# A change to a kernel

A Trainium2 kernel in raw Bass. Each change is traced through the code before it is run; then its result is given, and at the end why.

## The inputs

From the reference program:

~~~python
kernel_name = 'mk_macaron_d1_jaxref_r8_7181f5'
~~~

The reference program's inputs, by name, type and shape:

~~~text
L0_attn_x: float32 [8, 512, 128]
L0_attn_W_q: float32 [128, 128]
L0_attn_W_k: float32 [128, 128]
L0_attn_W_v: float32 [128, 128]
L0_attn_W_o: float32 [128, 128]
L0_ffn_ln1_g: float32 [128]
L0_ffn_ln1_b: float32 [128]
L0_ffn_Wqkv: float32 [128, 384]
L0_ffn_bqkv: float32 [384]
L0_ffn_Wo: float32 [128, 128]
L0_ffn_bo: float32 [128]
L0_ffn_ln2_g: float32 [128]
L0_ffn_ln2_b: float32 [128]
L0_ffn_gate_w: float32 [128, 8]
L0_ffn_W1: float32 [8, 128, 512]
L0_ffn_b1: float32 [8, 512]
L0_ffn_W2: float32 [8, 512, 128]
L0_ffn_b2: float32 [8, 128]
L0_ffn_rW1: float32 [128, 512]
L0_ffn_rb1: float32 [512]
L0_ffn_rW2: float32 [512, 128]
L0_ffn_rb2: float32 [128]
L0_ffn_coef_w: float32 [128, 2]
L0_ffn_coef_b: float32 [2]
~~~

## The kernel

This version passes the check below. Parts that the changes do not touch are left out, as marked.

~~~python
from contextlib import ExitStack
import concourse.bass as bass
from concourse import mybir
F32 = mybir.dt.float32
BF16 = mybir.dt.bfloat16
ALU = mybir.AluOpType
ACT = mybir.ActivationFunctionType
AX = mybir.AxisListType
P = 128
BATCH, SEQ, D = 8, 512, 128
HEADS, DH = 16, 8
TOKENS = BATCH * SEQ
TILES = TOKENS // P
TPB = SEQ // P
EXPERTS, FFN = 8, 512
FC = FFN // P
PARTS = 3
EPS = 1e-5
SCALE = float(DH) ** -0.5
Q_SLOTS = [(0, 3), (0, 2), (0, 1)]
K_SLOTS = [0, 0, 0, 1, 1, 2]
SLOT_ROWS = DH * len(K_SLOTS)
MAX_ROW = 96
VW = 2 * DH
HALF = HEADS // 2
def guard_first(r):
    return not (isinstance(r, int) and r <= 1)
def bcast_free(ap, n):
    return ap.unsqueeze(2).to_broadcast([ap.shape[0], ap.shape[1], n])
class Core:
    def __init__(self, nc, ctx, args):
        def sb(name, shape, dt=F32):
            return ctx.enter_context(nc.sbuf_tensor(name, shape, dt))
# ... lines 34 to 36 left out
        self.x_feat = sb("x_feat", [P, TOKENS])
        self.q_stack = [sb(f"q_stack{i}", [P, HEADS, SEQ], BF16) for i in range(2)]
        self.k_stack = [sb(f"k_stack{i}", [P, HEADS, SEQ], BF16) for i in range(2)]
        self.ident = sb("ident", [P, P])
# ... lines 41 to 53 left out
        def dram(name, shape, dt):
            return nc.dram_tensor(name, shape, dt).ap()
        self.sems = []
        self.q_dram = dram("q_dram", [BATCH, HEADS, PARTS, DH, SEQ], BF16)
        self.k_dram = dram("k_dram", [BATCH, HEADS, PARTS, DH, SEQ], BF16)
        self.v_dram = dram("v_dram", [BATCH, P, TPB * HEADS * VW], F32)
        self.o_dram = dram("o_dram", [P, TPB * SEQ], F32)
    def sem(self, name):
        self.sems.append(self.nc.alloc_semaphore(name))
        return self.sems[-1]
    def end_layer(self):
# ... lines 65 to 67 left out
def setup(k):
    nc, a = k.nc, k.a
    with ExitStack() as ctx:
        loaded = k.sem("loaded")
# ... lines 72 to 84 left out
        def _(sp):
            for dst, src in loads:
                sp.dma_start(dst, src).then_inc(loaded, 16)
            sp.wait_ge(zeroed, 3)
            sp.dma_start(k.gate_b[:, EXPERTS:], a["coef_b"]).then_inc(loaded, 16)
            sp.wait_ge(loaded, 16 * (len(loads) + 1))
        @block.gpsimd
        def _(pool):
            pool.memset(k.ident[:], 0.0).then_inc(filled, 1)
            pool.wait_ge(filled, 1)
            pool.affine_select(out=k.ident[:], in_=k.ident[:], compare_op=ALU.not_equal, fill=1.0,
                               base=0, pattern=[[-1, P]], channel_multiplier=1).then_inc(filled, 1)
            pool.wait_ge(filled, 2)
        @block.vector
        def _(dve):
            dve.memset(k.ones_row[:], 1.0).then_inc(zeroed, 1)
            for e in range(EXPERTS):
                last = dve.memset(k.rank[:, e:e + 1], float(EXPERTS - e))
            last.then_inc(zeroed, 1)
            dve.memset(k.gate_b[:], 0.0).then_inc(zeroed, 1)
            for t in (*k.q_stack, *k.k_stack):
                dve.memset(t[:], 0.0).then_inc(zeroed, 1)
            dve.wait_ge(zeroed, 7)
            for t in k.k_stack:
                dve.memset(t[MAX_ROW:MAX_ROW + PARTS, :, :], 1.0).then_inc(zeroed, 1)
            dve.wait_ge(zeroed, 9)
def layernorm(k, src, dst, name):
    nc = k.nc
    C = 4
    TC = TILES // C
    with ExitStack() as ctx:
        def sb(n, shape):
            return ctx.enter_context(nc.sbuf_tensor(f"{name}_{n}", shape, F32))
# ... lines 118 to 124 left out
        def _(act):
            for c in range(C):
                act.wait_ge(centered, c + 1)
                if c >= 2:
                    act.wait_ge(summed, c - 1)
                act.activation(square[:, c % 2], dst[:, c * TC:(c + 1) * TC, :],
                               ACT.Square).then_inc(squared, 1)
            act.wait_ge(summed, C + 1)
            act.activation(sd[:], var[:], ACT.Sqrt).then_inc(rooted, 1)
        @block.vector
        def _(dve):
            n = 0
            for c in range(C):
                dve.tensor_reduce(total[:, c * TC:(c + 1) * TC], src[:, c * TC:(c + 1) * TC, :],
                                  AX.X, ALU.add).then_inc(done, 1)
            n += C
            dve.wait_ge(done, n)
            dve.tensor_scalar(total[:], total[:], -1.0 / D, None, ALU.mult).then_inc(done, 1)
            n += 1
            dve.wait_ge(done, n)
# ... lines 145 to 152 left out
            dve.wait_ge(summed, C)
            dve.tensor_scalar(var[:], var[:], 1.0 / D, EPS, ALU.mult, ALU.add).then_inc(summed, 1)
            dve.wait_ge(summed, C + 1)
            dve.wait_ge(rooted, 1)
            dve.reciprocal(r[:], sd[:]).then_inc(done, 1)
            for out, x0, x1 in ((t, r, r), (t, t, var)):
                n += 1
                dve.wait_ge(done, n)
                dve.tensor_tensor(out[:], x0[:], x1[:], ALU.mult).then_inc(done, 1)
            n += 1
            dve.wait_ge(done, n)
            dve.tensor_scalar(t[:], t[:], -0.5, 1.5, ALU.mult, ALU.add).then_inc(done, 1)
            n += 1
            dve.wait_ge(done, n)
            dve.tensor_tensor(r[:], r[:], t[:], ALU.mult).then_inc(done, 1)
            n += 1
            dve.wait_ge(done, n)
            dve.wait_ge(centered, C)
            for c in range(C):
                s = slice(c * TC, (c + 1) * TC)
                dve.tensor_tensor(dst[:, s, :], dst[:, s, :], bcast_free(r[:, s], D),
                                  ALU.mult).then_inc(done, 1)
            dve.wait_ge(done, n + C)
def to_features(k, src, gain, bias, name):
    nc = k.nc
    with ExitStack() as ctx:
        ps = ctx.enter_context(nc.psum_tensor(f"{name}_ps", [P, BATCH, SEQ], F32))
# ... lines 180 to 183 left out
        def _(pe):
            for t in range(TILES):
                last = pe.transpose(ps[:, t // TPB, (t % TPB) * P:(t % TPB + 1) * P], src[:, t, :],
                                    k.ident[:])
                if t % TPB == TPB - 1:
                    last.then_inc(turned, 1)
        @block.scalar
        def _(act):
            for b in range(0, BATCH, 2):
                act.wait_ge(turned, b + 1)
                act.activation(k.x_feat[:, b * SEQ:(b + 1) * SEQ], ps[:, b], ACT.Identity,
                               scale=gain, bias=bias).then_inc(moved, 1)
        @block.vector
        def _(dve):
            for b in range(1, BATCH, 2):
                dve.wait_ge(turned, b + 1)
                dve.tensor_scalar(k.x_feat[:, b * SEQ:(b + 1) * SEQ], ps[:, b], gain, bias,
                                  ALU.mult, ALU.add).then_inc(moved, 1)
            dve.wait_ge(moved, BATCH)
def project(k, rope, name):
    nc = k.nc
    RING = 3
    with ExitStack() as ctx:
        def sb(n, shape, dt=F32):
            return ctx.enter_context(nc.sbuf_tensor(f"{name}_{n}", shape, dt))
        def sem(n):
            return k.sem(f"{name}_{n}")
        ps = ctx.enter_context(nc.psum_tensor(f"{name}_ps", [P, RING, 2, SEQ], F32))
        ps_v = ctx.enter_context(nc.psum_tensor(f"{name}_psv", [P, 2, SEQ], F32))
# ... lines 213 to 227 left out
        def _(sp):
            if rope:
                sp.dma_start(table[:], k.a["rope"].rearrange("s p t -> p s t")).then_inc(t_loaded, 16)
                sp.wait_ge(t_loaded, 16)
            for n, (b, s) in enumerate(items):
                sp.wait_ge(third, n + 1)
                for i in range(PARTS):
                    sp.dma_start((k.q_dram, k.k_dram)[s][b, :, i],
                                 part[:, n % 2, i, :]).then_inc(stored[n % 2], 16)
                if s == 1:
                    sp.wait_ge(v_moved, b + 1)
                    sp.dma_start(k.v_dram[b], v_out[:, b % 2].rearrange("p t h w -> p (t h w)")
                                 ).then_inc(v_stored[b % 2], 16)
            for i in range(2):
                sp.wait_ge(stored[i], 16 * PARTS * BATCH)
                sp.wait_ge(v_stored[i], 16 * BATCH // 2)
        @block.tensor
        def _(pe):
            for n, (b, s) in enumerate(items):
                x = k.x_feat[:, b * SEQ:(b + 1) * SEQ]
                if n >= RING:
                    pe.wait_ge(taken, n - RING + 1)
                if rope:
                    pe.matmul(ps[:, n % RING, 0], k.a_w[:, 2 * s, :], x, start=True, stop=True)
                    pe.matmul(ps[:, n % RING, 1], k.a_w[:, 2 * s + 1, :], x, start=True,
                              stop=True).then_inc(projected, 1)
                else:
                    pe.matmul(ps[:, n % RING, 0], k.w_qkv[:, s * D:(s + 1) * D], x, start=True,
                              stop=True).then_inc(projected, 1)
                if s == 0:
                    if b >= 2:
                        pe.wait_ge(v_moved, b - 1)
                    for t in range(TPB):
                        out = ps_v[:, b % 2, t * P:(t + 1) * P]
                        xt = x[:, t * P:(t + 1) * P]
                        if rope:
                            last = pe.matmul(out, xt, k.a_w[:, 4, :], start=True, stop=True)
                        else:
                            pe.matmul(out, xt, k.w_qkv[:, 2 * D:], start=True, stop=False)
                            last = pe.matmul(out, k.ones_row[:], k.b_v[:], start=False, stop=True)
                    last.then_inc(v_done, 1)
        @block.scalar
        def _(act):
            def v_move(b):
                act.wait_ge(v_done, b + 1)
                act.wait_ge(v_ones, 1)
                if b >= 2:
                    act.wait_ge(v_stored[b % 2], 16 * (b // 2))
                act.copy(v_out[:, b % 2, :, :, 0:DH],
                         ps_v[:, b % 2].rearrange("p (t h d) -> p t h d", t=TPB, d=DH)
                         ).then_inc(v_moved, 1)
            def make_whole(n):
                act.wait_ge(projected, n + 1)
                if n >= 2:
                    act.wait_ge(less1, n - 1)
                act.activation(full[:, n % 2], ps[:, n % RING, 0], ACT.Identity,
                               bias=k.b_qk[:, n % 2:n % 2 + 1]).then_inc(taken, 1)
            for n, (b, s) in enumerate(items):
                if not rope:
                    make_whole(n)
                    act.wait_ge(taken, n + 1)
                else:
                    act.wait_ge(whole, n + 1)
                if n >= 2:
                    act.wait_ge(stored[n % 2], 16 * PARTS * (n // 2))
                act.copy(part[:, n % 2, 0, :], full[:, n % 2]).then_inc(first, 1)
                if s == 0:
                    v_move(b)
                act.wait_ge(less1, n + 1)
                act.copy(part[:, n % 2, 1, :], rest[:, n % 2]).then_inc(second, 1)
        @block.vector
        def _(dve):
            dve.memset(v_out[:, :, :, :, DH:], 1.0).then_inc(v_ones, 1)
            if rope:
                dve.wait_ge(t_loaded, 16)
            for n in range(len(items)):
                if rope:
                    dve.wait_ge(projected, n + 1)
                    if n >= 2:
                        dve.wait_ge(whole, n - 1)
                    dve.tensor_tensor(turn[:, n % 2, 0], ps[:, n % RING, 0], table[:, 0],
                                      ALU.mult).then_inc(rotated, 1)
                    dve.tensor_tensor(turn[:, n % 2, 1], ps[:, n % RING, 1], table[:, 1],
                                      ALU.mult).then_inc(taken, 1)
                dve.wait_ge(first, n + 1)
                if n >= 2:
                    dve.wait_ge(third, n - 1)
                dve.tensor_tensor(rest[:, n % 2], full[:, n % 2], part[:, n % 2, 0, :],
                                  ALU.subtract).then_inc(less1, 1)
        @block.gpsimd
        def _(pool):
            for n in range(len(items)):
                if rope:
                    pool.wait_ge(rotated, n + 1)
                    pool.wait_ge(taken, n + 1)
                    if n >= 2:
                        pool.wait_ge(less1, n - 1)
                    pool.tensor_tensor(full[:, n % 2], turn[:, n % 2, 0], turn[:, n % 2, 1],
                                       ALU.add).then_inc(whole, 1)
                pool.wait_ge(second, n + 1)
                pool.tensor_tensor(part[:, n % 2, 2, :], rest[:, n % 2], part[:, n % 2, 1, :],
                                   ALU.subtract).then_inc(third, 1)
def attend(k, name):
    nc = k.nc
    UNITS = 2 * HEADS
    GROUPS = HEADS // 4
    MAXES = HEADS * TPB
    HM = MAXES // 2
    LOADS = len(Q_SLOTS) + len(K_SLOTS)
    with ExitStack() as ctx:
        def sb(n, shape, dt=F32):
            return ctx.enter_context(nc.sbuf_tensor(f"{name}_{n}", shape, dt))
        def pb(n, shape):
            return ctx.enter_context(nc.psum_tensor(f"{name}_{n}", shape, F32))
        def sem(n):
            return k.sem(f"{name}_{n}")
        ps_q = pb("ps_q", [P, 2, SEQ])
        ps_k = pb("ps_k", [P, 2, 2, SEQ])
        ps_o = pb("ps_o", [P, SEQ])
        ps_m = pb("ps_m", [P, SEQ])
        probs = sb("probs", [P, 8, 2, SEQ])
        v_sb = [sb(f"v{i}", [P, TPB, HEADS, VW]) for i in range(2)]
        o_sb = sb("o_sb", [P, GROUPS, SEQ])
        o_num = sb("o_num", [P, SEQ])
        o_den = sb("o_den", [P, SEQ])
        maxes = sb("maxes", [P, MAXES])
        m_rest = sb("m_rest", [HM, P])
        m_part = sb("m_part", [HM, 2, PARTS, P], BF16)
        loaded = [sem("loaded0"), sem("loaded1")]
        v_loaded, o_zeroed = map(sem, ("v_loaded", "o_zeroed"))
        q_scored, q_maxed = map(sem, ("q_scored", "q_maxed"))
        m_turned, m_read, m_step, m_split = map(sem, ("m_turned", "m_read", "m_step", "m_split"))
        m_loaded = [sem("m_loaded0"), sem("m_loaded1")]
        k_scored, exp_done, pv_done, o_moved = map(sem, ("k_scored", "exp_done", "pv_done", "o_moved"))
        o_stored, o_loaded, o_inverted, o_divided = map(sem, (
            "o_stored", "o_loaded", "o_inverted", "o_divided"))
        block = ctx.enter_context(nc.Block())
        def rounds(eng, one):
            one(0, 0, True, False)
            one(1, 1, True, True)
            with eng.Fori(1, BATCH // 2 - 1) as i:
                one(2 * i, 0, True, True)
                one(2 * i + 1, 1, True, True)
            one(BATCH - 2, 0, True, True)
            one(BATCH - 1, 1, True, True)
            one(BATCH, 0, False, True)
        def load_stack(sp, b, par, half):
            h = slice(half * HALF, (half + 1) * HALF)
            row = 0
            for p0, np_ in Q_SLOTS:
                sp.dma_start(k.q_stack[par][row:row + np_ * DH, h, :],
                             k.q_dram[b, h, p0:p0 + np_].rearrange("h i d t -> (i d) h t")
                             ).then_inc(loaded[half], 16)
                row += np_ * DH
            for s, p0 in enumerate(K_SLOTS):
                sp.dma_start(k.k_stack[par][s * DH:(s + 1) * DH, h, :],
                             k.k_dram[b, h, p0].rearrange("h d t -> d h t")
                             ).then_inc(loaded[half], 16)
        def load_max(sp, idx, par, half):
            sp.wait_ge(m_split, idx + 1)
            for i in range(PARTS):
                sp.dma_start(k.q_stack[par][MAX_ROW + i:MAX_ROW + i + 1, half * HALF:(half + 1) * HALF, :],
                             m_part[:, half, i, :]).then_inc(m_loaded[half], 16)
        o_rows = k.o_dram.rearrange("(g c) (j t) -> j g c t", g=4, j=GROUPS)
        def regroup(sp, count):
            sp.wait_ge(o_moved, GROUPS * count)
            sp.dma_start(k.o_dram, o_sb[:].rearrange("p j t -> p (j t)")).then_inc(o_stored, 16)
            sp.wait_ge(o_stored, 16 * count)
            for j in range(GROUPS):
                rows = slice(32 * j, 32 * j + 32)
                sp.dma_start(o_num[rows, :], o_rows[j, :, 0:DH, :]).then_inc(o_loaded, 16)
                sp.dma_start(o_den[rows, :], o_rows[j, :, DH:VW, :]).then_inc(o_loaded, 16)
        @block.sync
        def _(sp):
            load_stack(sp, 0, 0, 0)
            load_stack(sp, 0, 0, 1)
            def one(r, par, pass1, pass2):
                if pass2:
                    load_max(sp, 2 * r - 1, 1 - par, 1)
                if pass1:
                    if pass2:
                        sp.wait_ge(v_loaded, 16 * r)
                        sp.wait_ge(pv_done, 8 * r - 8)
                    sp.dma_start(v_sb[par][:].rearrange("p t h w -> p (t h w)"),
                                 k.v_dram[r]).then_inc(v_loaded, 16)
                last = isinstance(r, int) and r >= BATCH - 1
                if not last:
                    if pass2:
                        sp.wait_ge(k_scored, UNITS * r - UNITS + UNITS // 2)
                    else:
                        sp.wait_ge(loaded[0], 16 * LOADS)
                    load_stack(sp, r + 1, 1 - par, 0)
                if pass1:
                    load_max(sp, 2 * r, par, 0)
                if not last:
                    if pass2:
                        sp.wait_ge(k_scored, UNITS * r)
                    else:
                        sp.wait_ge(loaded[1], 16 * LOADS)
                    load_stack(sp, r + 1, 1 - par, 1)
                if pass2:
                    regroup(sp, r)
            rounds(sp, one)
        @block.tensor
        def _(pe):
            def one(r, par, pass1, pass2):
                for h in range(HEADS):
                    if pass2:
                        b2 = r - 1
                        for w in (2 * h, 2 * h + 1):
                            j, half, g = w // 8, w % 8 // 4, w % 4
                            head = 4 * j + g
                            if w == 0:
                                pe.wait_ge(m_loaded[0], 16 * PARTS * r)
                            if w == UNITS // 2:
                                pe.wait_ge(m_loaded[1], 16 * PARTS * r)
                            if w >= 2 or guard_first(r):
                                pe.wait_ge(exp_done, UNITS * b2 + w - 1)
                            for i in range(2):
                                kt = 2 * half + i
                                last = pe.matmul(
                                    ps_k[:, w % 2, i],
                                    k.k_stack[1 - par][:, head, kt * P:(kt + 1) * P],
                                    k.q_stack[1 - par][:, head, :], start=True, stop=True)
                            last.then_inc(k_scored, 1)
                    if pass1:
                        if h == 0:
                            pe.wait_ge(loaded[0], 16 * LOADS * (r + 1))
                        if h == HALF:
                            pe.wait_ge(loaded[1], 16 * LOADS * (r + 1))
                        for t in range(TPB):
                            n = h * TPB + t
                            if n >= 2 or pass2:
                                pe.wait_ge(q_maxed, MAXES * r + n - 1)
                            pe.matmul(ps_q[:, n % 2], k.q_stack[par][0:MAX_ROW, h, t * P:(t + 1) * P],
                                      k.k_stack[par][0:MAX_ROW, h, :], start=True,
                                      stop=True).then_inc(q_scored, 1)
                    if pass2 and h == 0:
                        pe.wait_ge(q_maxed, MAXES * r)
                        pe.wait_ge(m_read, 2 * r - 1)
                        pe.transpose(ps_m[0:HM, 0:P], maxes[:, HM:], k.ident[:]).then_inc(m_turned, 1)
                    if pass1 and h == HALF:
                        pe.wait_ge(q_maxed, MAXES * r + HM)
                        if pass2:
                            pe.wait_ge(m_read, 2 * r)
                        pe.transpose(ps_m[0:HM, 0:P], maxes[:, 0:HM], k.ident[:]).then_inc(m_turned, 1)
                    if pass2:
                        due = [h // 2 - 1] if h % 2 == 0 and h >= 2 else []
                        if h == HEADS - 1:
                            due = [7]
                        for v in due:
                            attend_v(r, par, v)
            def attend_v(r, par, v):
                b2 = r - 1
                j, half = v // 2, v % 2
                pe.wait_ge(exp_done, UNITS * b2 + 4 * v + 4)
                if v == 0:
                    pe.wait_ge(o_zeroed, 1)
                    pe.wait_ge(v_loaded, 16 * r)
                if half == 0 and (j > 0 or guard_first(r)):
                    pe.wait_ge(o_moved, GROUPS * b2 + j)
                for i in range(2):
                    for g in range(4):
                        last = pe.matmul(
                            ps_o[32 * g:32 * g + VW, :], v_sb[1 - par][:, 2 * half + i, 4 * j + g, :],
                            probs[:, 4 * half + g, i, :], start=(half == 0 and i == 0),
                            stop=(half == 1 and i == 1), tile_position=(0, 32 * g))
                last.then_inc(pv_done, 1)
            rounds(pe, one)
        @block.vector
        def _(dve):
            dve.memset(ps_o[:], 0.0).then_inc(o_zeroed, 1)
            def split(b, half, later):
                idx = 2 * b + half
                dve.wait_ge(m_turned, idx + 1)
                if later:
                    dve.wait_ge(m_loaded[half], 16 * PARTS * b)
                m = ps_m[0:HM, 0:P]
                dve.tensor_scalar(m_part[:, half, 0, :], m, -1.0, None, ALU.mult).then_inc(m_step, 1)
                dve.wait_ge(m_step, 2 * idx + 1)
                dve.scalar_tensor_tensor(out=m_rest[:], in0=m, scalar=-1.0, in1=m_part[:, half, 0, :],
                                         op0=ALU.mult, op1=ALU.subtract).then_inc(m_read, 1)
                dve.wait_ge(m_read, idx + 1)
                dve.tensor_copy(m_part[:, half, 1, :], m_rest[:]).then_inc(m_step, 1)
                dve.wait_ge(m_step, 2 * idx + 2)
                dve.tensor_tensor(m_part[:, half, 2, :], m_rest[:], m_part[:, half, 1, :],
                                  ALU.subtract).then_inc(m_split, 1)
            def invert(count):
                dve.wait_ge(o_loaded, 32 * GROUPS * count)
                dve.reciprocal(o_den[:], o_den[:]).then_inc(o_inverted, 1)
            def one(r, par, pass1, pass2):
                for h in range(HEADS):
                    if pass1:
                        for t in range(TPB):
                            n = h * TPB + t
                            dve.wait_ge(q_scored, MAXES * r + n + 1)
                            dve.tensor_reduce(maxes[:, n:n + 1], ps_q[:, n % 2], AX.X,
                                              ALU.max).then_inc(q_maxed, 1)
                    if pass2 and h == 1:
                        split(r - 1, 1, guard_first(r))
                    if guard_first(r) and h == 3:
                        invert(r - 1)
                    if pass1 and h == HALF + 1:
                        split(r, 0, pass2)
            rounds(dve, one)
            invert(BATCH)
        @block.scalar
        def _(act):
            def move_o(r, j):
                b2 = r - 1
                act.wait_ge(pv_done, 8 * b2 + 2 * j + 2)
                if j == 0 and guard_first(r):
                    act.wait_ge(o_divided, b2)
                act.copy(o_sb[:, j, :], ps_o[:]).then_inc(o_moved, 1)
            def one(r, par, pass1, pass2):
                if not pass2:
                    return
                b2 = r - 1
                for h in range(HEADS):
                    for w in (2 * h, 2 * h + 1):
                        act.wait_ge(k_scored, UNITS * b2 + w + 1)
                        if w % 4 == 0 and (w >= 8 or guard_first(r)):
                            act.wait_ge(pv_done, 8 * b2 + w // 4 - 1)
                        act.activation(probs[:, w % 8], ps_k[:, w % 2], ACT.Exp,
                                       scale=SCALE).then_inc(exp_done, 1)
                    if h % 4 == 1 and h >= 5:
                        move_o(r, h // 4 - 1)
                move_o(r, GROUPS - 1)
            rounds(act, one)
        @block.gpsimd
        def _(pool):
            def one(r, par, pass1, pass2):
                if not pass2:
                    return
                pool.wait_ge(o_inverted, r)
                pool.tensor_tensor(k.x_feat[:, bass.ds((r - 1) * SEQ, SEQ)], o_num[:], o_den[:],
                                   ALU.mult).then_inc(o_divided, 1)
                pool.wait_ge(o_divided, r)
            rounds(pool, one)
def output(k, w, bias, dst, name):
    nc = k.nc
    with ExitStack() as ctx:
        ps = ctx.enter_context(nc.psum_tensor(f"{name}_ps", [P, BATCH, SEQ], F32))
# ... lines 571 to 574 left out
        def _(pe):
            for t in range(TILES):
                out = ps[:, t // TPB, (t % TPB) * P:(t % TPB + 1) * P]
                last = pe.matmul(out, k.x_feat[:, t * P:(t + 1) * P], w, start=True, stop=bias is None)
                if bias is not None:
                    last = pe.matmul(out, k.ones_row[:], bias, start=False, stop=True)
                if t % TPB == TPB - 1:
                    last.then_inc(multiplied, 1)
        @block.vector
        def _(dve):
            for b in range(BATCH):
                d = dst[:, b * TPB:(b + 1) * TPB, :].rearrange("p t d -> p (t d)")
                dve.wait_ge(multiplied, b + 1)
                dve.tensor_tensor(d, d, ps[:, b], ALU.add).then_inc(added, 1)
            dve.wait_ge(added, BATCH)
def gate(k, name):
    nc = k.nc
    E = EXPERTS
    with ExitStack() as ctx:
        def sb(n, shape, dt=F32):
            return ctx.enter_context(nc.sbuf_tensor(f"{name}_{n}", shape, dt))
        def sem(n):
            return k.sem(f"{name}_{n}")
        ps = ctx.enter_context(nc.psum_tensor(f"{name}_ps", [P, TILES, E + 2], F32))
        ps_t = ctx.enter_context(nc.psum_tensor(f"{name}_pst", [P, 2, SEQ], F32))
        ps_b = ctx.enter_context(nc.psum_tensor(f"{name}_psb", [P, 4, SEQ], F32))
# ... lines 601 to 609 left out
        SOFT = [(0, slice(0, E)), (1, slice(E, E + 2))]
        @block.tensor
        def _(pe):
            for t in range(TILES):
                pe.matmul(ps[:, t, :], k.x_feat[:, t * P:(t + 1) * P], k.gate_w[:], start=True, stop=False)
                last = pe.matmul(ps[:, t, :], k.ones_row[:], k.gate_b[:], start=False, stop=True)
            last.then_inc(logits, 1)
            pe.wait_ge(weighed, 1)
            for b in range(BATCH):
                if b >= 2:
                    pe.wait_ge(w_moved, b - 1)
                for t in range(TPB):
                    last = pe.transpose(ps_t[0:E + 1, b % 2, t * P:(t + 1) * P],
                                        k.w_token[:, b * TPB + t, :], k.ident[:])
                last.then_inc(turned, 1)
                pe.wait_ge(w_moved, b + 1)
                if b >= 4:
                    pe.wait_ge(added, b - 3)
                for t in range(TPB):
                    last = pe.matmul(ps_b[:, b % 4, t * P:(t + 1) * P], w_row[:, b % 2, t * P:(t + 1) * P],
                                     k.b_down[:], start=True, stop=True)
                last.then_inc(biased, 1)
        @block.scalar
        def _(act):
            act.wait_ge(step, 5)
            act.activation(prob[:], logit[:], ACT.Exp).then_inc(exped, 1)
            for b in range(BATCH):
                act.wait_ge(turned, b + 1)
                if b >= 2:
                    act.wait_ge(biased, b - 1)
                act.copy(w_row[:, b % 2, :], ps_t[0:E + 1, b % 2, :]).then_inc(w_moved, 1)
        @block.vector
        def _(dve):
# ... lines 643 to 668 left out
            for b in range(BATCH):
                d = k.y_tok[:, b * TPB:(b + 1) * TPB, :].rearrange("p t d -> p (t d)")
                dve.wait_ge(biased, b + 1)
                dve.tensor_tensor(d, d, ps_b[:, b % 4], ALU.add).then_inc(added, 1)
            dve.wait_ge(added, BATCH)
def experts(k, name):
    nc = k.nc
    E = EXPERTS + 1
    RING = 3
    with ExitStack() as ctx:
        def sb(n, shape, dt=F32):
            return ctx.enter_context(nc.sbuf_tensor(f"{name}_{n}", shape, dt))
        def sem(n):
            return k.sem(f"{name}_{n}")
# ... lines 683 to 686 left out
        ps_h = ctx.enter_context(nc.psum_tensor(f"{name}_psh", [P, 4, SEQ], F32))
        ps_y = ctx.enter_context(nc.psum_tensor(f"{name}_psy", [P, RING, SEQ], F32))
# ... lines 689 to 693 left out
        def _(sp):
            sp.dma_start(b1[:], k.a["b1"]).then_inc(b_loaded, 16)
            for e in range(E):
                one, two = (k.a["w1"][e], k.a["w2"][e]) if e < E - 1 else (k.a["rw1"], k.a["rw2"])
                sp.dma_start(w1[:, e, :], one).then_inc(w_loaded[e], 16)
                sp.dma_start(w2[:, e], two.rearrange("(c p) d -> p c d", p=P)).then_inc(w_loaded[e], 16)
            for s in w_loaded:
                sp.wait_ge(s, 32)
        @block.tensor
        def _(pe):
            def go_up(b, e, later):
                if e < E:
                    pe.wait_ge(w_loaded[e], 32)
                for c in range(FC):
# ... lines 708 to 710 left out
                    pe.matmul(ps_h[:, c], w1[:, e, c * P:(c + 1) * P],
                              k.x_feat[:, bass.ds(b * SEQ, SEQ)], start=True, stop=True).then_inc(up, 1)
            def go_down(b, e, later):
                pe.wait_ge(gelu, E * FC * b + FC * (e + 1))
# ... lines 715 to 722 left out
            def one(b, later):
                go_up(b, 0, later)
                for e in range(E):
                    if e + 1 < E:
                        go_up(b, e + 1, later)
                    go_down(b, e, later)
# ... lines 729 to 732 left out
        def _(act):
            act.wait_ge(b_loaded, 16)
            def one(b, later):
                for e in range(E):
                    if e >= RING or later:
                        act.wait_ge(down, E * b + e - RING + 1)
                    for c in range(FC):
                        act.wait_ge(up, E * FC * b + e * FC + c + 1)
                        act.activation(hidden[:, e % RING, c, :], ps_h[:, c], ACT.Gelu,
                                       bias=b1[:, e, c:c + 1]).then_inc(gelu, 1)
            one(0, False)
            with act.Fori(1, BATCH) as b:
                one(b, True)
        @block.vector
        def _(dve):
            with dve.Fori(0, BATCH) as b:
                for e in range(E):
                    dve.wait_ge(down, E * b + e + 1)
                    if e > 0:
                        dve.wait_ge(summed, (E * b + e) * TPB)
                    for t in range(TPB):
                        y = k.y_tok[:, bass.ds(b * TPB + t, 1), :].rearrange("p t d -> p (t d)")
                        w = k.w_token[:, bass.ds(b * TPB + t, 1), e]
                        dve.scalar_tensor_tensor(out=y, in0=ps_y[:, e % RING, t * P:(t + 1) * P], scalar=w,
                                                 in1=y, op0=ALU.mult, op1=ALU.add).then_inc(summed, 1)
                dve.wait_ge(summed, (E * b + E) * TPB)
                y = k.y_tok[:, bass.ds(b * TPB, TPB), :]
                x = k.x_tok[:, bass.ds(b * TPB, TPB), :]
                dve.scalar_tensor_tensor(out=x, in0=y, scalar=0.5, in1=x, op0=ALU.mult,
                                         op1=ALU.add).then_inc(halved, 1)
            dve.wait_ge(halved, BATCH)
# ... lines 764 to 769 left out
        def _(sp):
            sp.dma_start(out.rearrange("b (t p) d -> p (b t) d", p=P), k.x_tok[:]).then_inc(stored, 16)
            sp.wait_ge(stored, 16)
def ffn_layer(k, name):
    layernorm(k, k.x_tok, k.y_tok, f"{name}_outer")
    with k.nc.sbuf_tensor(f"{name}_z", [P, TILES, D], F32) as z:
# ... lines 776 to 780 left out
    with k.nc.sbuf_tensor(f"{name}_z2", [P, TILES, D], F32) as z:
# ... lines 782 to 786 left out
def attention_layer(k, name):
    with k.nc.sbuf_tensor(f"{name}_z", [P, TILES, D], F32) as z:
# ... lines 789 to 816 left out
def kernel(**inputs):
# ... lines 818 to 839 left out
    for name, a in arrays.items():
        feeds[f"in_{name}"] = np.ascontiguousarray(a)
        args[name] = nc.dram_tensor(f"in_{name}", a.shape, F32, kind="ExternalInput").ap()
    out = nc.dram_tensor("out", (BATCH, SEQ, D), F32, kind="ExternalOutput").ap()
# ... lines 844 to 847 left out
~~~

## The check

Each version is built for the chip and then run in the instruction-level simulator with its race detector on. The run must end, and the outputs must be finite and agree with the reference within bounds. A version can fail by a data race, a semaphore race, a deadlock, NaN or inf, wrong values, a read of memory that it has not written, or a refusal by the build. The simulator fills memory that was never written with NaN and refuses most reads of bytes that still belong to an earlier tile. The race detector takes semaphore waits and drains, with what follows from them, as order. Queue order serves between TensorE's matmuls and transposes, except in the row-tile case below; on another engine it does not order a compute instruction's write after an earlier compute instruction's read, whatever the distance. It also counts as data races, when nothing orders them, two engines on one PSUM bank and 32-partition quadrant, reads included; two matmuls from different row tiles of one tiling mode into one bank and quadrant; and two Pool instructions in which different Q7 cores both read or both write the same 16 partitions, the cores being counted from each operand's start partition. A wait on an engine's compute instruction covers its earlier compute instructions. Most reads of SBUF or PSUM bytes last written under another tensor's name are refused, padding included.

## Change 1, to the kernel above

~~~diff
--- before.py
+++ after.py
@@ -21,7 +21,7 @@
 K_SLOTS = [0, 0, 0, 1, 1, 2]
 SLOT_ROWS = DH * len(K_SLOTS)
 MAX_ROW = 96
-VW = 2 * DH
+VW = DH + 1
 HALF = HEADS // 2
 def guard_first(r):
     return not (isinstance(r, int) and r <= 1)
@@ -58,6 +58,7 @@
         self.k_dram = dram("k_dram", [BATCH, HEADS, PARTS, DH, SEQ], BF16)
         self.v_dram = dram("v_dram", [BATCH, P, TPB * HEADS * VW], F32)
         self.o_dram = dram("o_dram", [P, TPB * SEQ], F32)
+        self.d_dram = dram("d_dram", [HEADS, SEQ], F32)
     def sem(self, name):
         self.sems.append(self.nc.alloc_semaphore(name))
         return self.sems[-1]
@@ -333,6 +334,8 @@
     GROUPS = HEADS // 4
     MAXES = HEADS * TPB
     HM = MAXES // 2
+    RING = 3
+    TURN = (HM + TPB, MAXES + 1)
     LOADS = len(Q_SLOTS) + len(K_SLOTS)
     with ExitStack() as ctx:
         def sb(n, shape, dt=F32):
@@ -341,26 +344,28 @@
             return ctx.enter_context(nc.psum_tensor(f"{name}_{n}", shape, F32))
         def sem(n):
             return k.sem(f"{name}_{n}")
-        ps_q = pb("ps_q", [P, 2, SEQ])
+        ps_q = pb("ps_q", [P, RING, SEQ])
         ps_k = pb("ps_k", [P, 2, 2, SEQ])
         ps_o = pb("ps_o", [P, SEQ])
-        ps_m = pb("ps_m", [P, SEQ])
         probs = sb("probs", [P, 8, 2, SEQ])
         v_sb = [sb(f"v{i}", [P, TPB, HEADS, VW]) for i in range(2)]
         o_sb = sb("o_sb", [P, GROUPS, SEQ])
         o_num = sb("o_num", [P, SEQ])
         o_den = sb("o_den", [P, SEQ])
+        den = sb("den", [P, SEQ // DH])
         maxes = sb("maxes", [P, MAXES])
+        m_row = sb("m_row", [HM, P])
         m_rest = sb("m_rest", [HM, P])
         m_part = sb("m_part", [HM, 2, PARTS, P], BF16)
         loaded = [sem("loaded0"), sem("loaded1")]
         v_loaded, o_zeroed = map(sem, ("v_loaded", "o_zeroed"))
         q_scored, q_maxed = map(sem, ("q_scored", "q_maxed"))
-        m_turned, m_read, m_step, m_split = map(sem, ("m_turned", "m_read", "m_step", "m_split"))
+        m_turned, m_moved, m_first, m_less, m_second, m_split = map(sem, (
+            "m_turned", "m_moved", "m_first", "m_less", "m_second", "m_split"))
         m_loaded = [sem("m_loaded0"), sem("m_loaded1")]
         k_scored, exp_done, pv_done, o_moved = map(sem, ("k_scored", "exp_done", "pv_done", "o_moved"))
-        o_stored, o_loaded, o_inverted, o_divided = map(sem, (
-            "o_stored", "o_loaded", "o_inverted", "o_divided"))
+        o_stored, n_loaded, d_loaded, d_inverted, d_stored, d_spread, o_divided = map(sem, (
+            "o_stored", "n_loaded", "d_loaded", "d_inverted", "d_stored", "d_spread", "o_divided"))
         block = ctx.enter_context(nc.Block())
         def rounds(eng, one):
             one(0, 0, True, False)
@@ -383,8 +388,8 @@
                 sp.dma_start(k.k_stack[par][s * DH:(s + 1) * DH, h, :],
                              k.k_dram[b, h, p0].rearrange("h d t -> d h t")
                              ).then_inc(loaded[half], 16)
-        def load_max(sp, idx, par, half):
-            sp.wait_ge(m_split, idx + 1)
+        def load_max(sp, b, par, half):
+            sp.wait_ge(m_split, 2 * b + half + 1)
             for i in range(PARTS):
                 sp.dma_start(k.q_stack[par][MAX_ROW + i:MAX_ROW + i + 1, half * HALF:(half + 1) * HALF, :],
                              m_part[:, half, i, :]).then_inc(m_loaded[half], 16)
@@ -394,22 +399,31 @@
             sp.dma_start(k.o_dram, o_sb[:].rearrange("p j t -> p (j t)")).then_inc(o_stored, 16)
             sp.wait_ge(o_stored, 16 * count)
             for j in range(GROUPS):
-                rows = slice(32 * j, 32 * j + 32)
-                sp.dma_start(o_num[rows, :], o_rows[j, :, 0:DH, :]).then_inc(o_loaded, 16)
-                sp.dma_start(o_den[rows, :], o_rows[j, :, DH:VW, :]).then_inc(o_loaded, 16)
+                sp.dma_start(den[32 * j:32 * j + 32, :],
+                             o_rows[j, :, DH, :].rearrange("g (c t) -> g c t", c=DH)
+                             ).then_inc(d_loaded, 16)
+                sp.dma_start(o_num[32 * j:32 * j + 32, :], o_rows[j, :, 0:DH, :]).then_inc(n_loaded, 16)
+        def spread(sp, count):
+            sp.wait_ge(d_inverted, count)
+            sp.dma_start(k.d_dram.rearrange("h (c t) -> (h c) t", c=DH), den[:]).then_inc(d_stored, 16)
+            sp.wait_ge(d_stored, 16 * count)
+            sp.dma_start(o_den[:], k.d_dram.unsqueeze(1).to_broadcast([HEADS, DH, SEQ])
+                         ).then_inc(d_spread, 16)
         @block.sync
         def _(sp):
             load_stack(sp, 0, 0, 0)
             load_stack(sp, 0, 0, 1)
             def one(r, par, pass1, pass2):
                 if pass2:
-                    load_max(sp, 2 * r - 1, 1 - par, 1)
+                    load_max(sp, r - 1, 1 - par, 1)
                 if pass1:
                     if pass2:
                         sp.wait_ge(v_loaded, 16 * r)
                         sp.wait_ge(pv_done, 8 * r - 8)
                     sp.dma_start(v_sb[par][:].rearrange("p t h w -> p (t h w)"),
                                  k.v_dram[r]).then_inc(v_loaded, 16)
+                if guard_first(r):
+                    spread(sp, r - 1)
                 last = isinstance(r, int) and r >= BATCH - 1
                 if not last:
                     if pass2:
@@ -418,7 +432,7 @@
                         sp.wait_ge(loaded[0], 16 * LOADS)
                     load_stack(sp, r + 1, 1 - par, 0)
                 if pass1:
-                    load_max(sp, 2 * r, par, 0)
+                    load_max(sp, r, par, 0)
                 if not last:
                     if pass2:
                         sp.wait_ge(k_scored, UNITS * r)
@@ -428,107 +442,98 @@
                 if pass2:
                     regroup(sp, r)
             rounds(sp, one)
+            spread(sp, BATCH)
         @block.tensor
         def _(pe):
+            def await_slot(r, u, later):
+                if u < RING and not later:
+                    return
+                before = u - RING
+                if before % (MAXES + 2) in TURN:
+                    pe.wait_ge(m_moved, 2 * r + (1 if before == TURN[0] else 0))
+                else:
+                    pe.wait_ge(q_maxed, MAXES * r + before + 1 - (before > TURN[0]) + (before < 0))
+            def score_queries(r, par, n, later):
+                h, t = n // TPB, n % TPB
+                u = n + (n >= TURN[0])
+                if n == 0:
+                    pe.wait_ge(loaded[0], 16 * LOADS * (r + 1))
+                if n == HM:
+                    pe.wait_ge(loaded[1], 16 * LOADS * (r + 1))
+                await_slot(r, u, later)
+                pe.matmul(ps_q[:, u % RING], k.q_stack[par][0:MAX_ROW, h, t * P:(t + 1) * P],
+                          k.k_stack[par][0:MAX_ROW, h, :], start=True, stop=True).then_inc(q_scored, 1)
+            def turn_maxes(r, half, later):
+                u = TURN[half]
+                await_slot(r, u, later)
+                pe.wait_ge(q_maxed, MAXES * r + HM * (half + 1))
+                pe.transpose(ps_q[0:HM, u % RING, 0:P], maxes[:, half * HM:(half + 1) * HM],
+                             k.ident[:]).then_inc(m_turned, 1)
+            def score_keys(r, par, w):
+                b2 = r - 1
+                j, half, g = w // 8, w % 8 // 4, w % 4
+                head = 4 * j + g
+                if w == 0:
+                    pe.wait_ge(m_loaded[0], 16 * PARTS * r)
+                if w == UNITS // 2:
+                    pe.wait_ge(m_loaded[1], 16 * PARTS * r)
+                if w >= 2 or guard_first(r):
+                    pe.wait_ge(exp_done, UNITS * b2 + w - 1)
+                for i in range(2):
+                    kt = 2 * half + i
+                    last = pe.matmul(ps_k[:, w % 2, i], k.k_stack[1 - par][:, head, kt * P:(kt + 1) * P],
+                                     k.q_stack[1 - par][:, head, :], start=True, stop=True)
+                last.then_inc(k_scored, 1)
+            def apply_v(r, par, v, i):
+                b2 = r - 1
+                j, half = v // 2, v % 2
+                if i == 0:
+                    pe.wait_ge(exp_done, UNITS * b2 + 4 * v + 4)
+                    if v == 0:
+                        pe.wait_ge(o_zeroed, 1)
+                        pe.wait_ge(v_loaded, 16 * r)
+                    if half == 0 and (j > 0 or guard_first(r)):
+                        pe.wait_ge(o_moved, GROUPS * b2 + j)
+                for g in range(4):
+                    last = pe.matmul(
+                        ps_o[32 * g:32 * g + VW, :], v_sb[1 - par][:, 2 * half + i, 4 * j + g, :],
+                        probs[:, 4 * half + g, i, :], start=(half == 0 and i == 0),
+                        stop=(half == 1 and i == 1), tile_position=(0, 32 * g))
+                if i == 1:
+                    last.then_inc(pv_done, 1)
             def one(r, par, pass1, pass2):
                 for h in range(HEADS):
-                    if pass2:
-                        b2 = r - 1
-                        for w in (2 * h, 2 * h + 1):
-                            j, half, g = w // 8, w % 8 // 4, w % 4
-                            head = 4 * j + g
-                            if w == 0:
-                                pe.wait_ge(m_loaded[0], 16 * PARTS * r)
-                            if w == UNITS // 2:
-                                pe.wait_ge(m_loaded[1], 16 * PARTS * r)
-                            if w >= 2 or guard_first(r):
-                                pe.wait_ge(exp_done, UNITS * b2 + w - 1)
-                            for i in range(2):
-                                kt = 2 * half + i
-                                last = pe.matmul(
-                                    ps_k[:, w % 2, i],
-                                    k.k_stack[1 - par][:, head, kt * P:(kt + 1) * P],
-                                    k.q_stack[1 - par][:, head, :], start=True, stop=True)
-                            last.then_inc(k_scored, 1)
-                    if pass1:
-                        if h == 0:
-                            pe.wait_ge(loaded[0], 16 * LOADS * (r + 1))
-                        if h == HALF:
-                            pe.wait_ge(loaded[1], 16 * LOADS * (r + 1))
-                        for t in range(TPB):
-                            n = h * TPB + t
-                            if n >= 2 or pass2:
-                                pe.wait_ge(q_maxed, MAXES * r + n - 1)
-                            pe.matmul(ps_q[:, n % 2], k.q_stack[par][0:MAX_ROW, h, t * P:(t + 1) * P],
-                                      k.k_stack[par][0:MAX_ROW, h, :], start=True,
-                                      stop=True).then_inc(q_scored, 1)
-                    if pass2 and h == 0:
-                        pe.wait_ge(q_maxed, MAXES * r)
-                        pe.wait_ge(m_read, 2 * r - 1)
-                        pe.transpose(ps_m[0:HM, 0:P], maxes[:, HM:], k.ident[:]).then_inc(m_turned, 1)
+                    for w in (2 * h, 2 * h + 1):
+                        if pass2:
+                            score_keys(r, par, w)
+                        if pass1:
+                            score_queries(r, par, 2 * w, pass2)
+                            score_queries(r, par, 2 * w + 1, pass2)
+                        if pass2 and w >= 4:
+                            if w % 2 == 0:
+                                apply_v(r, par, w // 4 - 1, w % 4 // 2)
                     if pass1 and h == HALF:
-                        pe.wait_ge(q_maxed, MAXES * r + HM)
-                        if pass2:
-                            pe.wait_ge(m_read, 2 * r)
-                        pe.transpose(ps_m[0:HM, 0:P], maxes[:, 0:HM], k.ident[:]).then_inc(m_turned, 1)
-                    if pass2:
-                        due = [h // 2 - 1] if h % 2 == 0 and h >= 2 else []
-                        if h == HEADS - 1:
-                            due = [7]
-                        for v in due:
-                            attend_v(r, par, v)
-            def attend_v(r, par, v):
-                b2 = r - 1
-                j, half = v // 2, v % 2
-                pe.wait_ge(exp_done, UNITS * b2 + 4 * v + 4)
-                if v == 0:
-                    pe.wait_ge(o_zeroed, 1)
-                    pe.wait_ge(v_loaded, 16 * r)
-                if half == 0 and (j > 0 or guard_first(r)):
-                    pe.wait_ge(o_moved, GROUPS * b2 + j)
-                for i in range(2):
-                    for g in range(4):
-                        last = pe.matmul(
-                            ps_o[32 * g:32 * g + VW, :], v_sb[1 - par][:, 2 * half + i, 4 * j + g, :],
-                            probs[:, 4 * half + g, i, :], start=(half == 0 and i == 0),
-                            stop=(half == 1 and i == 1), tile_position=(0, 32 * g))
-                last.then_inc(pv_done, 1)
+                        turn_maxes(r, 0, pass2)
+                if pass2:
+                    apply_v(r, par, 7, 0)
+                    apply_v(r, par, 7, 1)
+                if pass1:
+                    turn_maxes(r, 1, pass2)
             rounds(pe, one)
         @block.vector
         def _(dve):
             dve.memset(ps_o[:], 0.0).then_inc(o_zeroed, 1)
-            def split(b, half, later):
-                idx = 2 * b + half
-                dve.wait_ge(m_turned, idx + 1)
-                if later:
-                    dve.wait_ge(m_loaded[half], 16 * PARTS * b)
-                m = ps_m[0:HM, 0:P]
-                dve.tensor_scalar(m_part[:, half, 0, :], m, -1.0, None, ALU.mult).then_inc(m_step, 1)
-                dve.wait_ge(m_step, 2 * idx + 1)
-                dve.scalar_tensor_tensor(out=m_rest[:], in0=m, scalar=-1.0, in1=m_part[:, half, 0, :],
-                                         op0=ALU.mult, op1=ALU.subtract).then_inc(m_read, 1)
-                dve.wait_ge(m_read, idx + 1)
-                dve.tensor_copy(m_part[:, half, 1, :], m_rest[:]).then_inc(m_step, 1)
-                dve.wait_ge(m_step, 2 * idx + 2)
-                dve.tensor_tensor(m_part[:, half, 2, :], m_rest[:], m_part[:, half, 1, :],
-                                  ALU.subtract).then_inc(m_split, 1)
             def invert(count):
-                dve.wait_ge(o_loaded, 32 * GROUPS * count)
-                dve.reciprocal(o_den[:], o_den[:]).then_inc(o_inverted, 1)
+                dve.wait_ge(d_loaded, 16 * GROUPS * count)
+                dve.reciprocal(den[:], den[:]).then_inc(d_inverted, 1)
             def one(r, par, pass1, pass2):
-                for h in range(HEADS):
+                for n in range(MAXES):
                     if pass1:
-                        for t in range(TPB):
-                            n = h * TPB + t
-                            dve.wait_ge(q_scored, MAXES * r + n + 1)
-                            dve.tensor_reduce(maxes[:, n:n + 1], ps_q[:, n % 2], AX.X,
-                                              ALU.max).then_inc(q_maxed, 1)
-                    if pass2 and h == 1:
-                        split(r - 1, 1, guard_first(r))
-                    if guard_first(r) and h == 3:
+                        dve.wait_ge(q_scored, MAXES * r + n + 1)
+                        dve.tensor_reduce(maxes[:, n:n + 1], ps_q[:, (n + (n >= TURN[0])) % RING], AX.X,
+                                          ALU.max).then_inc(q_maxed, 1)
+                    if guard_first(r) and n == 12:
                         invert(r - 1)
-                    if pass1 and h == HALF + 1:
-                        split(r, 0, pass2)
             rounds(dve, one)
             invert(BATCH)
         @block.scalar
@@ -539,31 +544,62 @@
                 if j == 0 and guard_first(r):
                     act.wait_ge(o_divided, b2)
                 act.copy(o_sb[:, j, :], ps_o[:]).then_inc(o_moved, 1)
+            def move_max(r, half, later):
+                act.wait_ge(m_turned, 2 * r + half + 1)
+                if half or later:
+                    act.wait_ge(m_split, 2 * r + half)
+                act.mul(m_row[:], ps_q[0:HM, TURN[half] % RING, 0:P], -1.0).then_inc(m_first, 1)
+                if later:
+                    act.wait_ge(m_loaded[half], 16 * PARTS * r)
+                act.wait_ge(m_first, 2 * r + half + 1)
+                act.mul(m_part[:, half, 0, :], ps_q[0:HM, TURN[half] % RING, 0:P],
+                        -1.0).then_inc(m_moved, 1)
             def one(r, par, pass1, pass2):
-                if not pass2:
-                    return
-                b2 = r - 1
                 for h in range(HEADS):
-                    for w in (2 * h, 2 * h + 1):
-                        act.wait_ge(k_scored, UNITS * b2 + w + 1)
-                        if w % 4 == 0 and (w >= 8 or guard_first(r)):
-                            act.wait_ge(pv_done, 8 * b2 + w // 4 - 1)
-                        act.activation(probs[:, w % 8], ps_k[:, w % 2], ACT.Exp,
-                                       scale=SCALE).then_inc(exp_done, 1)
-                    if h % 4 == 1 and h >= 5:
-                        move_o(r, h // 4 - 1)
-                move_o(r, GROUPS - 1)
+                    if pass2:
+                        b2 = r - 1
+                        for w in (2 * h, 2 * h + 1):
+                            act.wait_ge(k_scored, UNITS * b2 + w + 1)
+                            if w % 4 == 0 and (w >= 8 or guard_first(r)):
+                                act.wait_ge(pv_done, 8 * b2 + w // 4 - 1)
+                            act.activation(probs[:, w % 8], ps_k[:, w % 2], ACT.Exp,
+                                           scale=SCALE).then_inc(exp_done, 1)
+                        if h % 4 == 2 and h >= 6:
+                            move_o(r, h // 4 - 1)
+                    if pass1 and h == HALF + 1:
+                        move_max(r, 0, pass2)
+                if pass2:
+                    move_o(r, GROUPS - 1)
+                if pass1:
+                    move_max(r, 1, pass2)
             rounds(act, one)
         @block.gpsimd
         def _(pool):
+            def split(r, half):
+                idx = 2 * r + half
+                pool.wait_ge(m_moved, idx + 1)
+                pool.tensor_tensor(m_rest[:], m_row[:], m_part[:, half, 0, :],
+                                   ALU.subtract).then_inc(m_less, 1)
+                pool.tensor_tensor(m_part[:, half, 1, :], m_row[:], m_part[:, half, 0, :],
+                                   ALU.subtract).then_inc(m_second, 1)
+                pool.wait_ge(m_less, idx + 1)
+                pool.wait_ge(m_second, idx + 1)
+                pool.tensor_tensor(m_part[:, half, 2, :], m_rest[:], m_part[:, half, 1, :],
+                                   ALU.subtract).then_inc(m_split, 1)
+            def divide(count):
+                pool.wait_ge(n_loaded, 16 * GROUPS * count)
+                pool.wait_ge(d_spread, 16 * count)
+                pool.tensor_tensor(k.x_feat[:, bass.ds((count - 1) * SEQ, SEQ)], o_num[:], o_den[:],
+                                   ALU.mult).then_inc(o_divided, 1)
             def one(r, par, pass1, pass2):
-                if not pass2:
-                    return
-                pool.wait_ge(o_inverted, r)
-                pool.tensor_tensor(k.x_feat[:, bass.ds((r - 1) * SEQ, SEQ)], o_num[:], o_den[:],
-                                   ALU.mult).then_inc(o_divided, 1)
-                pool.wait_ge(o_divided, r)
+                if guard_first(r):
+                    divide(r - 1)
+                if pass1:
+                    split(r, 0)
+                    split(r, 1)
             rounds(pool, one)
+            divide(BATCH)
+            pool.wait_ge(o_divided, BATCH)
 def output(k, w, bias, dst, name):
     nc = k.nc
     with ExitStack() as ctx:
~~~

### Trace

1. Hunks in order.
 - `VW = DH + 1`: value width 16 to 9; touches v_out, v_dram, v_sb, the ps_o rows.
 - `d_dram`: new DRAM tensor [16, 512].
 - attend constants: RING 3, `TURN = (HM + TPB, MAXES + 1)`. ps_q grows to 3 banks and ps_m goes. den and m_row are new, and semaphores are renamed.
 - `load_max` takes b and waits m_split at 2b+half+1.
 - `regroup` loads den and o_num; `spread` goes through d_dram into o_den.
 - PE: `await_slot`, `score_queries`, `turn_maxes`, `score_keys`, `apply_v`, in a new interleaving.
 - DVE: only the memset of ps_o, the reductions and `invert`.
 - ACT: `move_max` added; `move_o` now at `h % 4 == 2 and h >= 6`.
 - Pool: `split` and `divide`.

2. Constants. HEADS=16, HALF=8, UNITS=32, MAXES=64, HM=32, so TURN=(36, 65) and a round has 66 slots, a multiple of 3. PSUM holds 3+4+1 = 8 banks, the same count as 2+4+1+1. SBUF growth is small: den 256 B and m_row 512 B per partition, against smaller v_sb.

3. Does `await_slot` name the right reader? For u=0 in a later round, before=-3 is the previous round's u=63, n=62. It needs 64r-1, and the formula gives 64r-3+1+1 = 64r-1. For u=2, before=-1, and -1 % 66 = 65 is in TURN, so m_moved 2r is awaited. For u=39, before=36, m_moved 2r+1. For u=65, before=62 is n=61, and 62+1-1 = 62 is right. The reductions use `(n + (n >= TURN[0])) % RING`, the same slot. Slot reuse is closed by these waits.

4. Are the maxima split safely? ACT writes m_row after `act.wait_ge(m_split, 2 * r + half)`, so Pool's earlier reads are over. It writes part 0 after m_loaded[half] reaches 48r, so the earlier DMAs are done. Pool starts at m_moved idx+1, which follows both. The two first subtractions write different buffers, with the same cores on partitions 0-31. The third waits m_less and m_second. Pool reads only SBUF (m_row), and the Trainium skill's PSUM page bars it from PSUM, so that placement is legal. Closed.

5. Denominators. The den row 32j+8g+c holds head 4j+g, chunk c, and `"h (c t) -> (h c) t"` stores it in that order. The load into o_den repeats each head 8 times. The reciprocal waits d_loaded 64·count, the store waits d_inverted, the reload waits d_stored. The reload of o_den for a later count follows DVE's next inversion, not directly Pool's earlier read. However, that inversion needs regroup, which needs o_moved, and `move_o` for j=0 waits `o_divided, b2`. Closed.

6. VW=9: the matmul writes rows 32g to 32g+8 of ps_o; the other rows hold the memset's zeros, ordered by o_zeroed. v_out column 8 is set to 1.0 by `v_out[:, :, :, :, DH:]`. The denominator is `o_rows[j, :, DH, :]`, channel 8. Closed.

7. PE against ACT in round r=1, b2=0, first trips. PE issues `score_keys` w, two queries, and for even w ≥ 4 `apply_v(r, par, w // 4 - 1, w % 4 // 2)`.
 - w=4: v=0, i=0 needs exp_done 4. ACT can do exps 0..3 after k_scored 1..4.
 - w=6: v=0, i=1, pv_done becomes 1.
 - w=8: v=1, i=0 needs exp_done 8; here j=0, half=1, so no o_moved wait.
 - w=10: v=1, i=1, pv_done becomes 2.
 - w=12: v=2, i=0.

8. Does v=2 find ps_o released? j = 2//2 = 1 and half = 0, so `if half == 0 and (j > 0 or guard_first(r)):` makes PE execute `pe.wait_ge(o_moved, GROUPS * b2 + j)`, that is o_moved ≥ 1. The increment comes from ACT's `move_o(1, 0)`. ACT reaches it under `if h % 4 == 2 and h >= 6`, with h=6 giving 6//4-1 = 0. That line stands after the loop `for w in (2 * h, 2 * h + 1)`, so after the exps of w=12 and w=13.

9. Can ACT finish w=13? It waits `k_scored, UNITS * b2 + w + 1` = 14. PE increments k_scored once per `score_keys`. Before blocking it has issued w=0 to 12, which is 13 increments. `score_keys` for w=13 is next in the `for w in (2 * h, 2 * h + 1)` loop, behind `apply_v(1, par, 2, 0)`. PE's wait holds its stream, so k_scored stays at 13. ACT waits for 14 and never reaches `move_o`; o_moved stays at 0 and PE waits for 1.

10. Can another engine break the cycle? o_moved is incremented only in `move_o`, and k_scored only in `score_keys`. SP, DVE and Pool touch neither count. An earlier round leaves nothing, since r=0 has no pass2 and o_moved begins at 0. The old code had `h % 4 == 1 and h >= 5`, placing the move after w=10 and 11. It issued v=2 after both keys of h=6. The changed code moved the copy later and the matmul earlier.

11. A middle trip gives the same result: r=3, b2=2, PE at w=12 needs o_moved 9 while ACT needs k_scored 78 with 77 issued. The pattern also recurs for j=2 at w=20 (v=4) against ACT's h=10, which needs w=21. It is not a matter of timing.

12. Remaining places. `move_max` at h=9 needs the turn after h=8 and would not block: PE issues `score_keys` w=19 before query n=38, whose slot waits m_moved. The left-out parts do not enter this cycle. No build refusal or earlier race was found in the printed lines.

13. Forecast: the first attention's round r=1 stops with TensorE on o_moved ≥ 1 and ScalarE on k_scored ≥ 14. This cycle is certain on every schedule and precedes any output; nothing else found competes with it. A deadlock is expected.

Verdict before the run: it deadlocks (chance of passing: 2 in 100).

### Result

The version deadlocked.

~~~text
DeadlockException: Deadlock detected!
simulate(): machine quiescent with 58 timeline(s) still parked — deadlock:
  core 0 I-1394: parked on SemWait { wait: SyncWait { sync_type: semaphore, id: 146, ant_name: Some("f0_att_o_moved"), wait_mode: sem_ge_imm, wait_value: Some(1), wait_reg: None }, receive_overhead_ns: 29 }
  core 0 I-3641: parked on SemWait { wait: SyncWait { sync_type: semaphore, id: 133, ant_name: Some("f0_att_q_scored"), wait_mode: sem_ge_imm, wait_value: Some(91), wait_reg: None }, receive_overhead_ns: 7 }
~~~

## Trying a fix

Steps 8 to 10 found it: I-1394 is TensorE on `f0_att_o_moved` ≥ 1; I-3641 is VectorE on `q_scored` ≥ 91, query 26 behind it. ScalarE's line is not among the two shown. `move_o` must precede the exps of w=4j+12, as restored; PE's interleaving stays.

~~~diff
--- before.py
+++ after.py
@@ -565,5 +565,5 @@
                             act.activation(probs[:, w % 8], ps_k[:, w % 2], ACT.Exp,
                                            scale=SCALE).then_inc(exp_done, 1)
-                        if h % 4 == 2 and h >= 6:
+                        if h % 4 == 1 and h >= 5:
                             move_o(r, h // 4 - 1)
                     if pass1 and h == HALF + 1:
~~~

The moves for j=0, 1, 2 now follow w=11, 19, 27. Their `pv_done` counts 2, 4, 6 within the round come at w=10, 18, 26, so TensorE can supply them before it needs `o_moved`. The earlier `o_divided` wait needs the inversion after n=12, whose query is issued at w=6, so it closes no new cycle. No buffer or count changes. A race further on, hidden by the stop, is the remaining risk. Chance of passing: 88 in 100.

The patched version passed the check.

The run confirms that this line alone cures the deadlock; the patched version was not run on a chip. "must precede the exps of w=4j+12" is false: TensorE asks for `o_moved` at w=8j+12, so the move must precede the exp of w=8j+13. The patch gives up the change's later copy. Issuing `apply_v` at odd w, behind that key pair, would by the code be another place to mend (not run).

## Why change 1 failed

The rule comes from the code: an engine held at a semaphore wait issues nothing queued behind it, so the awaited increment must not depend on that work. Before the change two orders protected this: `attend_v` followed both key pairs of its head, and ScalarE moved at `h % 4 == 1`. A chip would be harmed too: the Trainium skill's page on debugging hangs lists an unsatisfiable set of semaphore waits as a cause (not run).

The trace in hindsight. The forecast was right, by the right cause. Steps 8 and 9 decided it, and both hold.

Step 10 is false in "SP, DVE and Pool touch neither count": SP waits on both, in `regroup` and before `load_stack`. It increments neither, so the cycle stands.

The later recurrences in step 11 are not run, since round 1 stops first. The pass of the patched version bears out, for the simulator, the slot, split and denominator readings of steps 3 to 6.

To carry over. When a change interleaves one engine's work more finely, take each wait on another engine and check that the increment stands, on that engine, before anything needing work queued behind the wait.
